# A change to a kernel

A Trainium2 kernel in raw Bass. Each change is traced through the code before it is run; then its result is given, and at the end why.

## The inputs

The reference program's inputs, by name, type and shape:

~~~text
x: float32 [8, 128, 128]
cond_1024: float32 [8, 128]
fside_Bx1x1024x16_0: float32 [8, 1, 128, 16]
L0_cond_router_W: float32 [256, 8]
L0_cond_router_bias: float32 [8]
L0_cond_w1: float32 [128, 256]
L0_cond_w3: float32 [128, 256]
L0_cond_w2: float32 [256, 128]
L0_cond_W1e: float32 [8, 128, 128]
L0_cond_W2e: float32 [8, 128, 128]
L0_ffn_router_w: float32 [8, 128]
L0_ffn_w1: float32 [128, 1536]
L0_ffn_w2: float32 [1536, 128]
L1_cond_W_z: float32 [128, 128]
L1_cond_U_z: float32 [128, 128]
L1_cond_C_z: float32 [128, 128]
L1_cond_b_z: float32 [128]
L1_cond_W_r: float32 [128, 128]
L1_cond_U_r: float32 [128, 128]
L1_cond_C_r: float32 [128, 128]
L1_cond_b_r: float32 [128]
L1_cond_W: float32 [128, 128]
L1_cond_U: float32 [128, 128]
L1_cond_C: float32 [128, 128]
L1_cond_b: float32 [128]
L1_ffn_W1: float32 [8, 128, 512]
L1_ffn_b1: float32 [8, 512]
L1_ffn_W2: float32 [8, 512, 128]
L1_ffn_b2: float32 [8, 128]
L1_ffn_gate_w: float32 [128, 8]
L1_ffn_gate_b: float32 [8]
L1_ffn_temperature: float32 []
L2_cond_W: float32 [128, 128]
L2_cond_fc_bias: float32 [128]
L2_ffn_gate_w: float32 [128, 8]
L2_ffn_gate_b: float32 [8]
L2_ffn_w1: float32 [8, 128, 512]
L2_ffn_b1: float32 [8, 512]
L2_ffn_w2: float32 [8, 512, 128]
L2_ffn_b2: float32 [8, 128]
L3_cond_Wx: float32 [128, 128]
L3_cond_Wh: float32 [128, 128]
L3_cond_b: float32 [128]
L3_ffn_P_w: float32 [64, 128]
L3_ffn_U1: float32 [12, 64]
L3_ffn_U2: float32 [12, 64]
L3_ffn_U3: float32 [12, 64]
L3_ffn_W1: float32 [12, 512, 128]
L3_ffn_W2: float32 [12, 128, 512]
L3_ffn_b2: float32 [12, 128]
~~~

## The kernel

This version passes the check below. Parts that the changes do not touch are left out, as marked.

~~~python
from contextlib import ExitStack
import concourse.bass as bass
from concourse import mybir
F32 = mybir.dt.float32
F32R = mybir.dt.float32r
ALU = mybir.AluOpType
ACT = mybir.ActivationFunctionType
AX = mybir.AxisListType
P = 128
B, T, D = 8, 128, 128
CT = 32
CHUNKS = T // CT
N = CT * B
TILES = N // P
E = 8
E3 = 12
NR3 = 3
F = 512
Q = F // P
R = 16
DA = 64
LU = E * Q // 2
RSQRT2 = 0.5 ** 0.5
TILE_M = 32
L0_EARLY = "C0 C1 C2 C3 F0 F1 F2 F3 F4 F5 C4 C5".split()
L0_LATE = "C0 C1 C2 C3 C4 C5 F0 F1 F2 F3 F4 F5".split()
L0_UNITS = [("C", i, 0) for i in range(6)]
for k in range(1, CHUNKS):
    for u in L0_LATE if k == CHUNKS - 1 else L0_EARLY:
        L0_UNITS += [(u[0], int(u[1]), k if u[0] == "C" else k - 1)]
L0_UNITS += [("F", i, CHUNKS - 1) for i in range(6)]
HOLD = 4
MID_SLOT = 7
PACE = 4, 8, 20, 24, 28
REST_C = 4
GRU_SLOT = L0_UNITS.index(("F", 5, 0)) + 5
def layer_units(stream, k, first=0, last=LU):
    return [(stream, i, k) for i in range(first, last)]
UNITS = L0_UNITS[:-HOLD] + layer_units("A", 0) + L0_UNITS[-HOLD:]
UNITS += layer_units("B", 0, 0, LU - HOLD)
for k in range(1, CHUNKS):
    UNITS += layer_units("A", k) + layer_units("B", k - 1, LU - HOLD)
    UNITS += layer_units("B", k, 0, LU - HOLD if k < CHUNKS - 1 else LU)
SLOTS = len(UNITS) + 2
AT = {u: n for n, u in enumerate(UNITS)}
A_START = AT["A", 0, 0]
C3 = AT["A", 0, CHUNKS - 1]
SIG_SLOT = [AT["C", 5, k] + 5 for k in range(CHUNKS)]
SIG_SLOT[2] = AT["C", 5, CHUNKS - 1] + 1
SIG_LATE = SIG_SLOT[1]
GELU_AGAIN = AT["F", 5, 1]
W1_SLOTS = [AT[stream, i, k] for k in (1, 2) for stream, i in zip("AAABBB", (7, 10, 13, 6, 7, 10))]
SETS = {0: 2, 4: 2, 8: 2, 12: 1, 14: 1}
SET_ENDS = [i + 2 * experts - 1 for i, experts in SETS.items()]
SET_EXPERTS = {i + 2 * experts - 1: experts for i, experts in SETS.items()}
BIAS_LAG = 7
def unit(n):
    return UNITS[n] if 0 <= n < len(UNITS) else ("", 0, 0)
def fills_y(u):
    return u[0] in "CF" and u[:2] != ("C", 0) or u[0] in "AB" and u[1] in SET_ENDS
DOWNS = [n for n, u in enumerate(UNITS) if fills_y(u)]
def filled_by(stream, i, k):
    return DOWNS.index(AT[stream, min(end for end in SET_ENDS if end >= i), k])
def gru_steps(n):
    if n >= A_START:
        return [n - A_START + CT] if n - A_START < (CHUNKS - 1) * CT else []
    return []
def beat(n, quarter):
    g = 4 * (n - GRU_SLOT) + quarter
    if not GRU_SLOT <= n < A_START or g // 3 >= CT or g % 3 == 2:
# ... lines 71 to 77 stand in the diff
W2_LATE = 6
B2_STEP = 12
L3_WIDE = 8
AHEAD = [C3 + CT - 3 + j for j in range(E3 // 2)]
def x_early(n):
    stream, i, k = unit(n)
    return [("logits0", k)] if (stream, i) == ("A", 0) else [("logits1", k)] if (stream, i) == ("B", 0) else []
def x_mid(n):
    names = [(name, unit(n - lag)[2]) for name, lag, place in (
        ("c", 4, ("C", 5)), ("f", 4, ("F", 5)), ("logits", 5, ("C", 5)), ("sum0", BIAS_LAG, ("A", 0)),
        ("sum1", BIAS_LAG, ("B", 0))) if unit(n - lag)[:2] == place]
    return names
def x_late(n):
    names = [("mid", m) for m in range(3) if n == MID_SLOT + m // 2]
    names += [("zp", unit(n - 3)[2])] if unit(n - 3)[:2] == ("A", LU - 1) else []
    names += [("mid", 3)] if n == MID_SLOT + 4 else []
    names += [("score", 0)] if n == L3_SCORE else []
    return names
X = []
for n in range(SLOTS):
    X += x_early(n) + x_mid(n) + x_late(n)
L3_UPS = [(e, q) for e in range(L3_WIDE) for q in range(Q)]
L3_UPS += [(e, 2 * half + h) for half in range(2) for h in range(2) for e in range(L3_WIDE, E3)]
L3_STEPS_FIRST = (1 + L3_UPS.index((E3 - 1, 1))) // 3
M_PRO, M_L3 = 2, 2
Y_L3 = 2 * E3 // 4
def down_groups(c):
    groups = [(i, e, 4) for i in range(TILES) for e in range(0, E3, 4)]
    return groups[:-1] + [(TILES - 1, E3 - 4, 2), (TILES - 1, E3 - 2, 2)] if c == CHUNKS - 1 else groups
def m_of(*name):
    return M_PRO + X.index(name)
U0_L3 = len(UNITS)
Y0_L3 = len(DOWNS)
M0_L3 = M_PRO + len(X)
def routed(l, k):
    return 2 * k + l + 1 + ((l, k) == (1, CHUNKS - 1))
def at(start, n):
    return slice(start, start + n)
def made_by_act(n):
    return sum(stream in "FAB" or stream == "C" and i > 1 for stream, i, c in UNITS[:n + 1])
class OwnOrder:
    def __init__(self, engine, sem):
        self.engine, self.sem, self.n = engine, sem, 0
    def __call__(self, instruction):
        instruction.then_inc(self.sem, 1)
        self.n += 1
        self.engine.wait_ge(self.sem, self.n)
def adaln_ffn_program(nc, a, out):
    with ExitStack() as ctx:
# ... lines 127 to 137 left out
        earlier = sb("earlier", [P, E3, E3])
# ... lines 139 to 144 left out
        rnn_w = sb("rnn_w", [P, 2, D])
# ... lines 146 to 161 left out
        product = sb("product", [P, 2 * N])
        h3 = sb("h3", [P, B + T * B])
        xT = h3[:, B:]
        x3 = sb("x3", [P, T * B])
        x_in = x3[:, :].rearrange("p (b d) -> p b d", b=B)
        x1 = sb("x1", [P, T * B])
# ... lines 168 to 249 left out
        comb_x = sb("comb_x", [P, T * B // P * E])
# ... lines 251 to 267 left out
        def mix_places(l, c):
            if (l, c) == (0, 0):
                places = (x3[:, 0:2 * N], 2), (x3[:, 2 * N:], 2), (l3_cmp_a[:, 0:3 * N], 3), (z1m, 1)
# ... lines 271 to 290 left out
        ZR = psum("ZR")
# ... lines 292 to 308 left out
        gru_zr, gru_gates, gru_rh = sem("gru_zr"), sem("gru_gates"), sem("gru_rh")
# ... lines 310 to 325 left out
        rnn_pre, rnn_h = sem("rnn_pre"), sem("rnn_h")
# ... lines 327 to 362 left out
        late_loads += [
# ... lines 364 to 366 left out
            (rnn_w[:, 0, :], a["L3_cond_Wx"]),
            (rnn_w[:, 1, :], a["L3_cond_Wh"]),
# ... lines 369 to 381 left out
        def _(sp):
            x_by_step = a["x"].rearrange("b t d -> t b d")
            sp.dma_start(x_in[0:CT, :, :], x_by_step[0:CT, :, :]).then_inc(ld_x[0], 16)
            sp.dma_start(x_in[CT:T, :, :], x_by_step[CT:T, :, :]).then_inc(ld_x[1], 16)
# ... lines 386 to 442 left out
            load_w2(0, AT["A", 7, CHUNKS - 1] + 1)
            for third in (1, 2):
                load_w2(third, AT["A", LU - 1, CHUNKS - 1] + 1 + 3 * (third - 1))
# ... lines 446 to 477 left out
        def _(pool):
# ... lines 479 to 512 left out
            g = T * B // P - TILES
# ... lines 514 to 532 left out
            def gru_keep_of(step):
# ... lines 534 to 536 left out
                pool.wait_ge(gru_gates, 2 * step + 2)
# ... lines 538 to 550 left out
            for step in range(T):
# ... lines 552 to 554 left out
            pool.wait_ge(y_full, DOWNS.index(AT["F", 5, CHUNKS - 1]) + 1)
# ... lines 556 to 567 left out
                pool.wait_ge(l3_hid_hi, 2 * c + half + 1)
                nc.gpsimd.tensor_tensor(out=hid3[1][:, half, :], in0=gated[:, half, :], in1=hid3[0][:, half, :],
                                        op=ALU.subtract).then_inc(l3_hid_all, 1)
            for j in POOL_FIRST:
                scaled_low(0, j)
            for c in range(CHUNKS - 1):
                for half in range(2):
                    hidden_low(c, half)
                for j in range(E3 // 2):
                    scaled_low(c + 1, j)
            for half in range(2):
                hidden_low(CHUNKS - 1, half)
        @block.scalar
        def _(sc):
            sc.dma_start(l0_w13[:, 0, :], a["L0_cond_w1"]).then_inc(ld_w13[0], 16)
            sc.dma_start(l0_w13[:, 1, :], a["L0_cond_w3"]).then_inc(ld_w13[1], 16)
            sc.wait_ge(ident_made, 1)
            nc.scalar.activation(table[:, :], ident[:, 0:1], ACT.Tanh)
            def load_small(loads):
                for dst, src in loads:
                    sc.dma_start(dst, src).then_inc(ld_small, 16)
            sc.wait_ge(zeros, 1)
            load_small(small_loads[:9])
            def sigmoid_c():
                sc.wait_ge(m_free, M_PRO)
                nc.scalar.activation(sig_a[:, 0:T * B // P * E], score[:, 0:T * B // P * E], ACT.Sigmoid).then_inc(l0_sig, 1)
            def mid_copies(n):
                if n == MID_SLOT + 1:
                    m = bank_of("mid", 0)
                    sc.wait_ge(m_full, m_of("mid", 0) + 1)
                    nc.scalar.activation(l2_uT[:, :], m[:, 0:P], ACT.Copy)
                    nc.scalar.activation(l2_wT[:, :], m[:, P:2 * P], ACT.Copy).then_inc(m_free, 1)
                if n == MID_SLOT + 2:
                    m = bank_of("mid", 2)
                    sc.wait_ge(m_full, m_of("mid", 2) + 1)
                    sc.wait_ge(m_free, m_of("mid", 1) + 1)
                    nc.scalar.activation(b1T[:, :], m[:, 0:2 * E * Q], ACT.Copy)
                    nc.scalar.activation(l3_uT[:, :], m[0:DA, 256:256 + NR3 * E3], ACT.Copy).then_inc(m_free, 1)
                if n == MID_SLOT + 5:
                    sc.wait_ge(m_full, m_of("mid", 3) + 1)
                    sc.wait_ge(m_free, m_of("mid", 3))
                    nc.scalar.activation(l3_sT[:, :], bank_of("mid", 3)[:, 0:NR3 * E3], ACT.Copy).then_inc(m_free, 1)
            def gru_gates_of(step):
                sc.wait_ge(gru_zr, 2 * step + 1)
                nc.scalar.activation(zr_s[:, 1, :], HH[:, at(step % CT * B, B)], ACT.Tanh, scale=0.5).then_inc(gru_gates, 1)
                sc.wait_ge(gru_zr, 2 * step + 2)
                nc.scalar.activation(zr_s[:, 0, :], ZR[:, at(step % CT * B, B)], ACT.Tanh, scale=0.5).then_inc(gru_gates, 1)
            def gru_cand_of(step):
                sc.wait_ge(gru_hh, step + 1)
# ... lines 617 to 623 stand in the diff
                if (stream, i) == ("C", 1) or not stream:
                    return
                sc.wait_ge(u_full, n + 1)
                if (stream, i) == ("C", 0):
                    nc.scalar.activation(act[:, :], U[n % 2][:, :], ACT.Tanh, scale=0.5).then_inc(e_full, 1)
                elif stream == "C":
                    nc.scalar.activation(gated[:, n % 4, :], U[n % 2][:, :], ACT.Gelu).then_inc(ga_full, 1)
                elif stream == "F":
                    nc.scalar.activation(relu[:, i % 2, :], U[n % 2][:, :], ACT.Relu).then_inc(relu_done, 1)
                else:
                    for h in range(2):
                        col = (stream == "B") * E * Q + 2 * i + h
                        last = nc.scalar.activation(gated[:, n % 4, h * N:(h + 1) * N], U[n % 2][:, h * N:(h + 1) * N],
                                                    ACT.Gelu, bias=b1T[:, col:col + 1])
                    last.then_inc(ga_full, 1)
            def square_l0(n):
                stream, i, k = unit(n)
                if stream == "F":
                    sc.wait_ge(relu_done, k * 6 + i + 1)
                    nc.scalar.activation(gated[:, n % 4, :], relu[:, i % 2, :], ACT.Square).then_inc(ga_full, 1)
            def sigmoid_l0(n):
                if n in SIG_SLOT:
                    sc.wait_ge(m_free, m_of("logits", SIG_SLOT.index(n)) + 1)
                    nc.scalar.activation(sig_a[:, 0:TILES * E], score[:, 0:TILES * E], ACT.Sigmoid).then_inc(l0_sig, 1)
            def table_of(func):
                nc.scalar.activation(table[:, :], ident[:, 0:1], func)
            def softmax_tanh(count, n, r=R12):
                sc.wait_ge(soft_gap, count)
                nc.scalar.activation(r[1][:, 0:n], r[5][:, 0:n], ACT.Tanh, scale=0.5).then_inc(soft_tanh, 1)
            def routing(n):
                for l, stream in enumerate("AB"):
                    if unit(n - 1)[:2] == (stream, 0):
                        softmax_tanh(routed(l, unit(n - 1)[2]), TILES * E)
                if n == L3_SCORE + 2:
                    softmax_tanh(2 * CHUNKS, TILES * NR3 * E3, R3)
            def l2_input(n):
                if unit(n - 4)[:2] == ("A", LU - 1):
                    k = unit(n - 4)[2]
                    sc.wait_ge(pre_full, k + 1)
                    nc.scalar.activation(l2_in[:, :], bank_of("zp", k)[:, 0:N], ACT.Gelu).then_inc(l2_gelu, 1)
            def scaled_first_high(j):
                sc.wait_ge(weighted_full, j + 1)
                sc.wait_ge(u_full, AT["B", 2 * j + 1, CHUNKS - 1] + 1)
                nc.scalar.activation(scaled[0][:, 2 * j:2 * j + 2, :].rearrange("p e n -> p (e n)"), l3_weighted[:, j % 2, :],
                                     ACT.Copy).then_inc(scaled_hi, 1)
            def l3_high(n):
                if n - 1 in AHEAD:
                    scaled_first_high(AHEAD.index(n - 1))
                if n in W1_SLOTS:
# ... lines 673 to 702 left out
                        load_small(small_loads[9:])
                    if quarter == 3 and n == 1:
                        sigmoid_c()
                    if quarter == 3 and n not in (SIG_LATE, SIG_SLOT[2]):
                        sigmoid_l0(n)
                    if quarter == 3 and n != SIG_LATE:
                        square_l0(n)
                    if quarter == 3 and n == A_START - 1:
                        table_of(ACT.Gelu)
            for n in range(A_START, SLOTS):
                steps, rnn = gru_steps(n), rnn_steps(n)
                for step in steps:
                    gru_gates_of(step)
                    gru_cand_of(step)
                for step in rnn[:1]:
                    rnn_step(step)
                l2_input(n)
                hidden(n)
                l3_high(n - 1)
                for step in rnn[1:]:
                    rnn_step(step)
                sigmoid_l0(n)
                routing(n)
                square_l0(n)
            for n in range(SLOTS, AHEAD[-1] + 3):
                if n - 2 in AHEAD:
                    scaled_first_high(AHEAD.index(n - 2))
            def idle(*_):
                pass
            def scaled_high(c, j):
                sc.wait_ge(weighted_full, c * (E3 // 2) + j + 1)
                nc.scalar.activation(scaled[0][:, 2 * j:2 * j + 2, :].rearrange("p e n -> p (e n)"), weighted[:, j % 2, :],
                                     ACT.Copy).then_inc(scaled_hi, 1)
            def l3(c, step, route_next):
                for half in range(2):
                    for s in range(L3_STEPS_FIRST, E3 * Q // 3) if half else range(L3_STEPS_FIRST):
                        step(s)
                        if s == 7 and route_next:
                            softmax_tanh(2 * CHUNKS + c + 2, TILES * NR3 * E3, R3)
                    sc.wait_ge(u_full, U0_L3 + c * 2 + half + 1)
                    sc.wait_ge(y_full, Y0_L3 + c * Y_L3)
                    nc.scalar.activation(gated[:, half, :], U[half][:, :], ACT.Gelu).then_inc(l3_hid, 1)
                    sc.wait_ge(l3_hid, 2 * c + half + 1)
                    nc.scalar.activation(hid3[0][:, half, :], gated[:, half, :], ACT.Copy).then_inc(l3_hid_hi, 1)
                n = 0
                for j in range(E3 // 2 + 1):
                    for q in range(4 if j < E3 // 2 else 0):
                        n += 1
                        if n % 3 != 0:
# ... lines 752 to 760 stand in the diff
                sc.dma_start(out[(TILES - 1) * (P // CT) + b, T - CT:T, :],
                             acc_a[b * CT:(b + 1) * CT, TILES - 1, :]).then_inc(out_last, 16)
        @block.vector
        def _(dve):
            own = OwnOrder(dve, dve_own)
            v = nc.vector
            def tt(out, in0, in1, op):
                return v.tensor_tensor(out=out, in0=in0, in1=in1, op=op)
            def ts(out, in0, s1, op0, s2=None, op1=None):
                if op1 is None:
                    return v.tensor_scalar(out, in0, s1, None, op0)
                return v.tensor_scalar(out, in0, s1, s2, op0, op1)
            def stt(out, in0, scalar, in1, op0, op1):
                return v.scalar_tensor_tensor(out=out, in0=in0, scalar=scalar, in1=in1, op0=op0, op1=op1)
            def grp(t, g, n):
                return t[:, 0:g * n].rearrange("p (g n) -> p g n", g=g)
            def over(t, g, n):
                return t[:, 0:g].unsqueeze(2).to_broadcast([P, g, n])
            def by_tile(bank):
                return bank[:, 0:TILES * D].rearrange("p (i d) -> p i d", i=TILES)
            def pairs(t, g, n):
                return t[:, 0:g * n * n].rearrange("p (g a b) -> p g a b", g=g, a=n)
            def not_less(scores, g, n, least):
                s = grp(scores, g, n)
                return tt(pairs(least, g, n), s.unsqueeze(2).to_broadcast([P, g, n, n]),
                          s.unsqueeze(3).to_broadcast([P, g, n, n]), ALU.is_ge)
            def rank_compare(scores, g, n, room, parts=range(3)):
                least, both = [pairs(t, g, n) for t in room]
                if 0 in parts:
                    own(not_less(scores, g, n, room[0]))
                if 1 in parts:
                    own(tt(least, least, earlier[:, 0:n, 0:n].unsqueeze(1).to_broadcast([P, g, n, n]), ALU.mult))
                if 2 in parts:
                    own(tt(both, least, least.rearrange("p g a b -> p g b a"), ALU.subtract))
            def rank_mask_top(g, n, room, r=R12, parts=range(2)):
                score, sig_a, sig_b, rank, mask, gap, top, den = r
                limit = limits[:, 0:E] if n == E else limits[:, E:]
                if 0 in parts:
                    own(v.tensor_reduce(out=grp(rank, g, n), in_=pairs(room[1], g, n), axis=AX.X, op=ALU.add))
                if 1 in parts:
                    own(tt(grp(mask, g, n), grp(rank, g, n), limit.unsqueeze(1).to_broadcast([P, g, n]), ALU.is_lt))
            def softmax_gaps(g, n, r=R12):
                score, sig_a, sig_b, rank, mask, gap, top, den = r
                own(v.tensor_reduce(out=top[:, 0:g], in_=grp(score, g, n), axis=AX.X, op=ALU.max))
                tt(grp(gap, g, n), grp(score, g, n), over(top, g, n), ALU.subtract).then_inc(soft_gap, 1)
            def softmax_terms(count, g, n, r=R12):
                m = g * n
                score, sig_a, sig_b, rank, mask, gap, top, den = r
                dve.wait_ge(soft_tanh, count)
                own(ts(sig_b[:, 0:m], sig_a[:, 0:m], -1.0, ALU.mult, 1.0, ALU.add))
# ... lines 811 to 827 left out
            def gru_reset(step):
                h = h_of(step - 1)
                dve.wait_ge(gru_gates, 2 * step + 1)
# ... lines 831 to 851 left out
            v.tensor_copy(xT[:, 0:N].rearrange("d (t b) -> d b t", b=B),
                          ZR[:, 0:N].rearrange("d (b t) -> d b t", b=B)).then_inc(x_first, 1)
            for i in range(2):
                dve.wait_ge(x_turned, i + 2)
                x_part(i, at(CT, T - CT)).then_inc(x_rest, 1)
# ... lines 857 to 868 left out
            v.tensor_copy(h3[:, 0:B], condT[:, :]).then_inc(set_up, 1)
            GX = T * B // P
# ... lines 871 to 1019 left out
            def weigh(n):
# ... lines 1021 to 1026 left out
                by_expert = [t[:, cols].rearrange("p (e i t) -> p e i t", i=TILES, t=P) for t in (product, Y[j % 2])]
                tt(by_expert[0], by_expert[1], mix_of(l, k, first, SET_EXPERTS[i]), ALU.mult).then_inc(y_free, 1)
                dve.wait_ge(y_free, j + 1)
            def add_weighed(n, part):
                stream, i, k = unit(n)
                l, x = int(stream == "B"), chunk_of(x1, k)
                ends = i == LU - 1
                ins = tt(chunk_of(x3, k) if ends and l else x, x, product[:, at(part * N, N)], ALU.add)
# ... lines 1035 to 1056 left out
            LAST_ADDS = [(LU - 1, 3, weigh), (LU - 1, 3, add_first)]
# ... lines 1058 to 1065 left out
            def layer_sums(n):
                stream, i, k = unit(n - 3)
                if (stream, i) == ("A", LU - 1):
# ... lines 1069 to 1071 left out
                if (stream, i) == ("A", LU - 1):
# ... lines 1073 to 1116 left out
            def l3_gather(c):
                dve.wait_ge(rnn_h, (c + 1) * CT)
                v.tensor_copy(l3_in.rearrange("p (b t) -> p b t", b=B),
                              h3[:, at(c * N + B, N)].rearrange("p (t b) -> p b t", b=B)).then_inc(l3_ready, 1)
            def l3_residual(c):
                dve.wait_ge(summed[1], c + 1)
                v.tensor_copy(x3_c.rearrange("p (b t) -> p b t", b=B),
                              x3[:, at(c * N, N)].rearrange("p (t b) -> p b t", b=B)).then_inc(l3_ready, 1)
# ... lines 1125 to 1234 left out
            def l3(c, route_next):
                m0, y0 = M0_L3 + c * M_L3, Y0_L3 + c * Y_L3
                own(v.tensor_copy(mix2[:, :, :], comb[:, :].rearrange("p (i r e) -> p i r e", i=TILES, r=NR3)[:, :, 1, :]))
                if route_next and c:
                    l3_gather(c + 1)
                if route_next:
                    l3_scores(m0, M[1])
                    l3_compare()
                    l3_mask()
                    softmax_terms(2 * CHUNKS + 2 + c, GR, E3, R3)
                    softmax_combine(GR, E3, comb, R3)
                for e in range(W2_LATE, E3 if c == 0 else 0):
                    w2_low(e)
                sums = m0 + 1 if route_next else m0
                dve.wait_ge(m_full, sums + 1)
                if c:
                    dve.wait_ge(out_done, c * (B * 16))
                v.tensor_copy(acc_a[:, :, :], by_tile(M[0])).then_inc(m_free, 1)
                dve.wait_ge(m_free, sums + 1)
                if route_next:
                    l3_residual(c + 1)
                    l3_weights(c + 1)
                for j, (i, e0, count) in enumerate(down_groups(c)):
                    dve.wait_ge(y_full, y0 + j + 1)
                    for e4 in range(count):
                        e = e0 + e4
                        ins = stt(acc_a[:, i, :], Y[j % 2][:, e4 * D:(e4 + 1) * D], mix2[:, i, e:e + 1], acc_a[:, i, :],
                                  ALU.mult, ALU.add)
                        if e4 < count - 1:
                            own(ins)
                        else:
                            ins.then_inc(y_free, 1)
                            dve.wait_ge(y_free, y0 + j + 1)
                    late = int(c == CHUNKS - 2)
                    if route_next and j >= late:
                        l3_scale(c + 1, j - late)
                if c == CHUNKS - 2:
                    l3_scale(c + 1, E3 // 2 - 1)
            for c in range(CHUNKS):
                l3(c, c < CHUNKS - 1)
        @block.tensor
        def _(pe):
            def mm(out, lhsT, rhs, start=True, stop=True, shared=False):
# ... lines 1278 to 1284 left out
            def tmm(out, lhsT, rhs, start=True, stop=True, shared=False):
                cols = lhsT.shape[-1]
                if width == whole:
                    return mm(out, lhsT, rhs, start, stop, shared)
                for col in range(0, cols, width):
                    part = at(col, min(width, cols - col))
                    last = mm(out[part, :], lhsT[:, part], rhs, start, stop, shared)
# ... lines 1292 to 1296 left out
            def mm3(out, lhsT, rhs, first, last, shared=False):
                mm(out, lhsT[0], rhs[0], first, False, shared)
                mm(out, lhsT[1], rhs[0], False, False, shared)
                return mm(out, lhsT[0], rhs[1], False, last, shared)
# ... lines 1301 to 1308 left out
            def keep_busy(products):
                for _ in range(products):
                    mm(HH[:, 0:P], ident[:, :], ident[:, :])
# ... lines 1312 to 1314 left out
            for b in range(B):
                last = nc.tensor.transpose(ZR[:, at(b * CT, CT)], x_in[0:CT, b, :], ident[0:CT, 0:CT])
            last.then_inc(x_turned, 1)
            keep_busy(4)
            def turn_rest():
                pe.wait_ge(ld_x[1], 16)
                for i in range(2):
                    for b in range(4):
                        last = nc.tensor.transpose(Y[i][:, b * T:(b + 1) * T], x_in[:, 4 * i + b, :], ident[:, :])
                    last.then_inc(x_turned, 1)
            def router_c():
                pe.wait_ge(ld_first, 16 * FIRST)
                pe.wait_ge(consts, 4)
                tmm(M[0][:, 0:B], cond[:, :], ident[0:B, 0:B])
                tmm(M[0][:, B:B + 3 * E + 1], ones_row[:, 0:P], rows[:, :])
                tmm(M[0][:, 64:64 + E], l0f_rw_in[:, :], ident[0:E, 0:E]).then_inc(m_full, 1)
                pe.wait_ge(x_rest, 2)
                rows_again = [l0_rw[:, half, :].unsqueeze(1).to_broadcast([P, P // E, E]) for half in range(2)]
                for i in range(T * B // P):
                    tmm(M[1][:, at(i * E, P)], xT[:, i * P:(i + 1) * P], rows_again[0])
                pe.wait_ge(set_up, 1)
                last = tmm(M[1][:, at(T * B // P * E, P)], cond_tok[:, :], rows_again[1])
                last.then_inc(m_full, 1)
            def bank(*name):
                wait_m(m_of(*name))
                return bank_of(*name)
            def later_set_up():
                pe.wait_ge(ld_small, 16 * SMALL)
                m = bank("mid", 0)
                turn(m[:, 0:P], l2_v[:, :])
                turn(m[:, P:2 * P], l2_w_in[:, :]).then_inc(m_full, 1)
                m = bank("mid", 1)
                pe.wait_ge(set_up, 2)
                tmm(m[0:40, 0:3 * D], cond_tok[:, 0:40], gru_c[:, :]).then_inc(m_full, 1)
            def address_set_up():
                m = bank("mid", 2)
                tmm(m[:, 0:2 * E * Q], b1_in[:, :], ident[0:2 * E * Q, 0:2 * E * Q])
                tmm(m[0:DA, 256:256 + NR3 * E3], l3_u_in[:, :], ident[0:NR3 * E3, 0:NR3 * E3]).then_inc(m_full, 1)
            def score_set_up():
                pe.wait_ge(m_free, m_of("mid", 2) + 1)
                m = bank("mid", 3)
                tmm(m[:, 0:NR3 * E3], l3_p_in[:, :], l3_uT[:, :]).then_inc(m_full, 1)
            def gru_inputs(chunk):
                for g, bank in ((0, ZR[:, 0:N]), (1, HH[:, 0:N]), (2, HH[:, N:2 * N])):
                    tmm(bank, pair_w[:, g * D:(g + 1) * D].bitcast(F32), sel_pair[:, :].bitcast(F32), g != 2, False, True)
                    tmm(bank, gru_w[:, g, :], x1[:, at(chunk * N, N)], False, False, True)
            def gru_gates_of(step):
                if step == 0:
                    pe.wait_ge(gru_scaled, 1)
                else:
                    pe.wait_ge(gru_h, step)
                if step == 0:
                    pe.wait_ge(pair_ready, 1)
                if step % CT == 0:
                    pe.wait_ge(m_free, m_of("f", step // CT) + 1)
                    gru_inputs(step // CT)
                h = h_states[:, at((step - 1) % CT * B, B)]
                for g in (1, 0):
                    tmm((ZR, HH)[g][:, at(step % CT * B, B)], gru_u[:, g, :], h, False, False, True).then_inc(gru_zr, 1)
            def gru_cand_of(step):
# ... lines 1375 to 1388 stand in the diff
                    pe.wait_ge(silu_done, k + 1)
                elif (stream, i) == ("C", 1):
                    pe.wait_ge(gd_full, k + 1)
                else:
                    pe.wait_ge(ga_full, made_by_act(n))
            def project(n, halves=(0, 1)):
                stream, i, k = unit(n)
                if not stream:
                    return
                if 0 in halves:
                    project_waits(n)
                for h in halves:
                    u = U[n % 2][:, h * N:(h + 1) * N]
                    if stream in "AB":
                        cols = at((2 * i + h) % Q * P, P)
                        last = tmm(u, up[stream == "B"][:, i // 2, cols], (l1_x, l2_x)[stream == "B"][:, :])
                    elif stream == "F":
                        last = tmm(u, l0f_up[:, at((2 * i + h) * P, P)], c0[k % 2][:, :])
                    else:
                        w = l0_w13[:, i, h * P:(h + 1) * P] if i < 2 else l0_up[:, 2 * (i - 2) + h, :]
                        last = tmm(u, w, xT[:, k * N:(k + 1) * N])
                if 1 in halves:
                    last.then_inc(u_full, 1)
            def project_waits(n):
                stream, i, k = unit(n)
                if n in (0, 1):
                    pe.wait_ge(ld_w13[n], 16)
                if n == 0:
                    pe.wait_ge(x_first, 1)
                if n == 2:
                    pe.wait_ge(ld_l0, 16 * L0_LOADS)
                if (stream, i, k) == ("F", 0, 0):
                    pe.wait_ge(ld_l0f, 16 * L0F_LOADS)
                if (stream, i) == ("F", 0):
                    pe.wait_ge(m_free, m_of("c", k) + 1)
                if (stream, i) == ("A", 0):
                    pe.wait_ge(l1_split, 2 * (k + 1))
                if (stream, i) == ("B", 0):
                    pe.wait_ge(m_free, m_of("zp", k) + 1)
                if stream in "AB" and (i, k) == (0, 0):
                    pe.wait_ge(ld_up[stream == "B"], 16 * (E // 2))
                if n >= 2:
                    wait_hidden(n - 2)
            def down_layer(n):
                stream, i, k = unit(n)
                j = filled_by(stream, i, k)
                cols = at(i // 2 % 2 * N if i < 12 else 0, N)
                pe.wait_ge(ga_full, made_by_act(n))
                if i in SETS:
# ... lines 1438 to 1520 left out
            def l2_pre(n):
                if unit(n - 4)[:2] == ("A", LU - 1):
# ... lines 1523 to 1525 left out
            def l2_inner(n):
                if unit(n - 3)[:2] == ("A", LU - 1):
                    k = unit(n - 3)[2]
                    m, x = bank("zp", k), x1[:, at(k * N, N)]
                    tmm(m[:, 0:N], pair_w[:, 3 * D:].bitcast(F32), sel_pair[:, :].bitcast(F32), True, False, True)
                    pe.wait_ge(summed[0], k + 1)
                    tmm(m[:, 0:N], l2_wT[:, :], x, False, False, True)
                    tmm(m[:, N:], l2_v[:, :], x, False, True, True).then_inc(m_full, 1)
            def idle(*_):
                pass
            def l3_scores(c, idx, bank, product):
                pe.wait_ge(l3_ready, 2 * c + 1)
                wait_m(idx)
                for i in range(TILES):
                    last = product(bank[:, i * NR3 * E3:(i + 1) * NR3 * E3], l3_in[:, i * P:(i + 1) * P], l3_sT[:, :])
                last.then_inc(m_full, 1)
            def l3_first(n):
                if n == L3_SCORE:
                    l3_scores(0, m_of("score", 0), bank_of("score", 0), tmm)
            for n in range(A_START):
                if n == GRU_SLOT:
                    use_columns(tiled)
                for quarter in range(4):
                    gates, cand_step = beat(n, quarter)
                    if gates is not None:
                        gru_gates_of(gates)
                    if cand_step is not None:
                        gru_cand_of(cand_step)
                    if quarter < 2:
                        project(n, (quarter,))
                    else:
                        if quarter == 2:
                            sums_l0(n)
                        down(n - 2, (quarter - 2,))
                if n == 0:
                    turn_rest()
                if n == 1:
                    router_c()
                if n == MID_SLOT:
                    later_set_up()
                if n == MID_SLOT + 1:
                    address_set_up()
                if n == MID_SLOT + 4:
                    score_set_up()
            for n in range(A_START, SLOTS):
                rnn = rnn_steps(n)
                for step in gru_steps(n):
                    gru_gates_of(step)
                logits(n)
                project(n)
                for step in gru_steps(n):
                    gru_cand_of(step)
                for step in rnn[:1]:
                    if step % CT == 0:
                        rnn_inputs(step // CT, tmm)
                    rnn_step(step, tmm)
                sums_l0(n)
                layer_bias(n)
                l2_pre(n)
                down(n - 2)
                for step in rnn[1:]:
                    rnn_step(step, tmm)
                l2_inner(n)
                l3_first(n)
            def l3(c, step, route_next):
                m0, y0 = M0_L3 + c * M_L3, Y0_L3 + c * Y_L3
                for n, (e, q) in enumerate(L3_UPS, 1):
                    if e % 2 == q == 0:
                        if c:
                            pe.wait_ge(scaled_all, (c - 1) * (E3 // 2) + len(POOL_FIRST) + e // 2 + 1)
                        else:
                            pe.wait_ge(*low_of(e // 2))
                    last = mm3(U[q // 2][:, q % 2 * N:(q % 2 + 1) * N], [w[:, e, q * P:(q + 1) * P] for w in l3_up],
                               [x[:, e, :] for x in scaled], e == q % 2 == 0, e == E3 - 1, True)
                    if q % 2 == 1 and e == E3 - 1:
                        last.then_inc(u_full, 1)
                    if n % 3 == 0:
                        step(n // 3 - 1)
                    if n == 8 and route_next:
                        l3_scores(c + 1, m0, M[1], mm)
                pe.wait_ge(l3_ready, 2 * c + 2)
                wait_m(m0 + 1 if route_next else m0)
                pe.wait_ge(third_ready, c + 1)
                for i in range(TILES):
                    mm(M[0][:, i * D:(i + 1) * D], dwT_third[:, i * P:(i + 1) * P], l3_b2[:, :], True, False)
                    last = mm(M[0][:, i * D:(i + 1) * D], x3_c[:, i * P:(i + 1) * P], ident[:, :], False, True)
                last.then_inc(m_full, 1)
                n = 0
                for j, (i, e0, count) in enumerate(down_groups(c)):
                    pe.wait_ge(y_free, y0 + j - 1)
                    if c == i == 0:
                        pe.wait_ge(w2_split, e0 + count)
                    for q in range(2 * Q):
                        hid, w = (hid3[0], (0, 1)) if q < Q else (hid3[1], (0,))
                        if j == 0 and q % 2 == 0:
                            pe.wait_ge(l3_hid_hi if q < Q else l3_hid_all, 2 * c + q % Q // 2 + 1)
                        b = q % Q
                        hid = hid[:, b // 2, (b % 2) * N + i * P:(b % 2) * N + (i + 1) * P]
                        for side in w:
                            last = mm(Y[j % 2][:, 0:count * D].rearrange("p (e d) -> p e d", e=count), hid,
                                      l3_dn[side][:, at(e0, count), b, :], q == side == 0, q == 2 * Q - 1)
                        if q == 2 * Q - 1:
                            last.then_inc(y_full, 1)
                        if q % 2 == 1:
                            n += 1
# ... lines 1631 to 1640 stand in the diff
        "L1_cond_U_z", "L1_cond_C_z", "L1_cond_b_z", "L1_cond_W_r", "L1_cond_U_r", "L1_cond_C_r", "L1_cond_b_r",
        "L1_cond_W", "L1_cond_U", "L1_cond_C", "L1_cond_b", "L1_ffn_W1", "L1_ffn_b1", "L1_ffn_W2", "L1_ffn_b2",
        "L1_ffn_gate_w", "L1_ffn_gate_b", "L1_ffn_temperature", "L2_cond_W", "L2_cond_fc_bias", "L2_ffn_gate_w",
        "L2_ffn_gate_b", "L2_ffn_w1", "L2_ffn_b1", "L2_ffn_w2", "L2_ffn_b2", "L3_cond_Wx", "L3_cond_Wh", "L3_cond_b",
        "L3_ffn_P_w", "L3_ffn_U1", "L3_ffn_U2", "L3_ffn_U3", "L3_ffn_W1", "L3_ffn_W2", "L3_ffn_b2"]
def kernel(**inputs):
    import numpy as np
    import concourse.bacc as bacc
    from concourse.bass_utils import run_bass_kernel_spmd
    nc = bacc.Bacc("TRN2", target_bir_lowering=False, num_devices=1, dynamic_dma_scratch_size=1024)
    arrays, aps = {}, {}
    for name in _INS:
        arr = np.atleast_1d(np.ascontiguousarray(inputs[name]))
        arrays[name + "_dram"] = arr
        aps[name] = nc.dram_tensor(name + "_dram", arr.shape, F32, kind="ExternalInput").ap()
    out = nc.dram_tensor("out_dram", (B, T, D), F32, kind="ExternalOutput").ap()
    adaln_ffn_program(nc, aps, out)
    result = run_bass_kernel_spmd(nc, [arrays], core_ids=[0])
    return result.results[0]["out_dram"]
~~~

## The check

Each version is built for the chip and then run in the instruction-level simulator with its race detector on. The run must end, and the outputs must be finite and agree with the reference within bounds. A version can fail by a data race, a semaphore race, a deadlock, NaN or inf, wrong values, a read of memory that it has not written, or a refusal by the build. The simulator fills memory that was never written with NaN and refuses most reads of bytes that still belong to an earlier tile.

## Change 1, to the kernel above

~~~diff
--- before.py
+++ after.py
@@ -71,7 +71,11 @@
         return None, None
     return (g // 3, None) if g % 3 == 0 else (None, g // 3)
 def rnn_steps(n):
-    return [2 * (n - C3), 2 * (n - C3) + 1] if C3 <= n < C3 + CT else []
+    if C3 - CT <= n < C3:
+        return [n - (C3 - CT)]
+    return [CT + 2 * (n - C3), CT + 2 * (n - C3) + 1] if C3 <= n < C3 + CT else []
+def rnn_place(step):
+    return at((N if step // CT % 2 == 0 else 0) + step % CT * B, B)
 L3_SCORE, L3_DW = [C3 + CT // 2 + i for i in (0, 8)]
 W2_SLOTS = [C3 + CT // 2 + i for i in (-4, -3, -2, -1, 6, 7, 8, 9, 10, 11, 12, 13)]
 POOL_FIRST = [0, 1, 2, 4]
@@ -617,7 +621,7 @@
                 nc.scalar.activation(cand, HH[:, at(N + step % CT * B, B)], ACT.Tanh).then_inc(gru_cand, 1)
             def rnn_step(step):
                 sc.wait_ge(rnn_pre, step + 1)
-                nc.scalar.activation(h3[:, at((step + 1) * B, B)], ZR[:, at(step % CT * B, B)], ACT.Tanh,
+                nc.scalar.activation(h3[:, at((step + 1) * B, B)], ZR[:, rnn_place(step)], ACT.Tanh,
                                      bias=rnn_b[:, 0:1]).then_inc(rnn_h, 1)
             def hidden(n):
                 stream, i, k = unit(n)
@@ -752,9 +756,9 @@
                             step(16 + n - n // 3 - 1)
                     if route_next and j:
                         scaled_high(c + 1, j - 1)
-            for c in range(2):
-                l3(c, lambda s, c=c: rnn_step((c + 2) * CT + s), True)
-            l3(2, idle, True)
+            l3(0, lambda s: rnn_step((CHUNKS - 1) * CT + s), True)
+            for c in (1, 2):
+                l3(c, idle, True)
             l3(CHUNKS - 1, idle, False)
             sc.wait_ge(y_free, Y0_L3 + CHUNKS * Y_L3 + 1)
             for b in range(P // CT // 2, P // CT):
@@ -1375,14 +1379,19 @@
                 pe.wait_ge(gru_rh, step + 1)
                 tmm(HH[:, at(N + step % CT * B, B)], gru_u[:, 2, :], rh[:, :], False, False, True).then_inc(gru_hh, 1)
             def rnn_inputs(c, product):
-                if c:
-                    pe.wait_ge(rnn_h, c * CT)
+                if c == 1:
+                    pe.wait_ge(rnn_h, CT)
+                    pe.wait_ge(gru_gates, 2 * T)
+                if c == 2:
+                    pe.wait_ge(rnn_h, 2 * CT)
+                if c == 3:
+                    pe.wait_ge(rnn_h, 3 * CT)
                 pe.wait_ge(summed[1], c + 1)
-                product(ZR[:, 0:N], rnn_w[:, 0, :], x3[:, at(c * N, N)], True, False, True)
+                product(ZR[:, at(N if c % 2 == 0 else 0, N)], rnn_w[:, 0, :], x3[:, at(c * N, N)], c % 2 == 1, False, True)
             def rnn_step(step, product):
                 if step:
                     pe.wait_ge(rnn_h, step)
-                product(ZR[:, at(step % CT * B, B)], rnn_w[:, 1, :], h3[:, at(step * B, B)], False, False, True).then_inc(rnn_pre, 1)
+                product(ZR[:, rnn_place(step)], rnn_w[:, 1, :], h3[:, at(step * B, B)], False, False, True).then_inc(rnn_pre, 1)
             def wait_hidden(n):
                 stream, i, k = unit(n)
                 if (stream, i) == ("C", 0):
@@ -1631,10 +1640,10 @@
                             if n % 3 != 0:
                                 step(16 + n - n // 3 - 1)
             pe.wait_ge(w1_split, E3)
-            for c in range(2):
-                rnn_inputs(c + 2, mm)
-                l3(c, lambda s, c=c: rnn_step((c + 2) * CT + s, mm), True)
-            l3(2, idle, True)
+            rnn_inputs(CHUNKS - 1, mm)
+            l3(0, lambda s: rnn_step((CHUNKS - 1) * CT + s, mm), True)
+            for c in (1, 2):
+                l3(c, idle, True)
             l3(CHUNKS - 1, idle, False)
 _INS = ["x", "cond_1024", "fside_Bx1x1024x16_0", "L0_cond_router_W", "L0_cond_router_bias", "L0_cond_w1", "L0_cond_w3",
         "L0_cond_w2", "L0_cond_W1e", "L0_cond_W2e", "L0_ffn_router_w", "L0_ffn_w1", "L0_ffn_w2", "L1_cond_W_z",
~~~

### Trace

1. The diff, in order.
 - `rnn_steps`: one step per slot in C3-CT..C3-1, then two per slot from step CT. `rnn_place` puts even chunks in columns N..2N-1 and odd chunks in 0..N-1 of PSUM bank `ZR`.
 - ACT `rnn_step`: reads `ZR[:, rnn_place(step)]`, writes `h3`, uses `rnn_pre` and `rnn_h`.
 - ACT tail: only `l3(0, ...)` carries rnn steps, those of chunk 3. c = 1 and 2 are idle.
 - PE `rnn_inputs`: waits per chunk on `rnn_h`, with `gru_gates` at 2*T for c = 1; new columns; start is true only for odd c.
 - PE `rnn_step`: new columns.
 - PE tail: `rnn_inputs(CHUNKS - 1, mm)` and the matching step lambda.

2. Slot numbers. N = 32*8 = 256, CHUNKS = 4, LU = 8*4/2 = 16, HOLD = 4. As offsets from A_START:
 - A0 is at 0..15, the four held L0 units at 16..19, B0 units 0..11 at 20..31.
 - A1 is at 32..47, the last four of B0 at 48..51, B1 0..11 at 52..63.
 - A2 is at 64..79, the last four of B1 at 80..83, B2 0..11 at 84..95.
 - A3 is at 96..111, the last four of B2 at 112..115, B3 at 116..131.
 So C3 is offset 96 and C3-CT is offset 64.

3. Step coverage. Offset 64 gives step 0 and offset 95 gives step 31. Offset 96 gives 32, 33; offset 112 gives 64, 65; offset 127 gives 94, 95. The L3 pass of c = 0 covers 96 + s. Its halves run s from 0 to E3*Q//3 - 1 = 15. The down loop calls `step(16 + n - n // 3 - 1)` for n up to 24 on ACT: n = 1 gives 16, n = 23 gives 16+23-7-1 = 31. All 128 steps appear once, and ACT and PE go through the same step numbers. The count closes.

4. Do the written bits of `ZR` come out right? At offset 64, `gru_steps` gives 64+32 = 96, so `gru_gates_of(96)` runs first on PE and calls `gru_inputs(3)`. Its first `ZR[:, 0:N]` product has start = True. The Trainium skill's PSUM page says such a product clears the bits of the whole 2 KiB bank on the quadrants it writes. Then `rnn_inputs(0, tmm)` writes `ZR[:, 256:512]` with start False: the bits are clear, so it overwrites, and each `rnn_step` adds. Both use the same `tmm`. For c = 1, start True on 0..255 clears the bank again. Data stays and chunk 0 is already read, because `rnn_h` >= 32 is waited on. Chunk 2 then finds clear bits in the upper half. Chunk 3 has start True after `rnn_h` >= 96. The accumulation closes.

5. May chunk 1 overwrite GRU columns 0..255? `pe.wait_ge(gru_gates, 2 * T)` asks for 256. ACT adds two per step over 128 steps, and the last step, 127, runs at offset 95, before ACT's offset 96. PE issued those gates earlier too. The wait is reachable and covers the last z read.

6. Does a bank conflict arise between GRU and rnn chunk 0? At offsets 64..95 PE issues gates r and z, `project(n)`, the candidate product, then the rnn product into `ZR`. The candidate waits for `gru_rh`, and `gru_reset` needs `gru_gates` only at `2 * step + 1`, the r value. ACT's z read, `nc.scalar.activation(zr_s[:, 0, :], ZR[:, ...])`, increments to `2 * step + 2`. No printed PE wait of that slot covers that value: `rnn_h` >= step reaches back to ACT's slot n-1, and `project(n)` waits on work of slot n-2. A PE write at columns 256 and up can therefore coincide with an ACT read in the same bank. The columns are disjoint, so no byte is shared, and the overlap depends on timing. It stays a possible fault.

7. Are the x3 inputs ready for each chunk? `rnn_inputs` keeps `pe.wait_ge(summed[1], c + 1)`. The value counts finished chunks of layer B: `l3_residual(c)` waits for the same c + 1 before copying the final `x3` chunk. The increment itself, after `ends = i == LU - 1`, is in omitted lines.
 - c = 0 at offset 64 needs 1. B0 unit 15 is at offset 51, and its `down(n - 2)` with the sums is a few slots later. Reachable.
 - c = 1 at offset 96 needs 2. B1 unit 15 is at offset 83. Reachable.
 - c = 2: step 64 satisfies `step % CT == 0`, so the PE loop at offset 112 calls `rnn_inputs(2, tmm)` and waits for `summed[1]` >= 3. B2 unit 15 sits at offset 115.

8. Can anything fulfil that third count while PE stands at offset 112? `ends` requires i == 15, so the closing add of chunk 2 follows the weighing of unit ("B", 15, 2). That weighing reads `Y`, filled by PE's down products of that unit. `project(n)` for it is at PE slot offset 115 and `down(n - 2)` is at offset 117, both behind the wait in the one PE instruction stream. At offset 112, of the last four of B2, only ("B", 12, 2) has been projected, and `down(n - 2)` of that slot is still ahead as well. DVE waits for `y_full`, PE waits for DVE: a closed cycle on every schedule.

9. Did the old placement have this problem? It put steps 32.. at offset 112, needing count 2 (B1 unit 15 at offset 83), and chunk 2 after the whole slot loop, past B3. The move of chunk 2 from after SLOTS into offset 112 makes the wait unmeetable. The same order shows on ACT: `rnn_step(64)` waits for `rnn_pre` >= 65 before `hidden(n)` of offset 112, so ACT also stops.

10. Chunk 3 at the tail needs `summed[1]` >= 4, after B3 is issued in the slot loop. Reachable by itself, but PE never arrives. In L3, `l3_gather` waits for `(c + 1) * CT`, which those steps would have supplied.

11. Ranking. The possible PE/ACT overlap in bank `ZR` comes earlier in time, but depends on the schedule and touches different columns. The wait for `summed[1]` >= 3 at offset 112 depends on PE work of offsets 115 to 117 and cannot be met on any schedule. The forecast is a hang, with the bank conflict as the runner-up.

Verdict before the run: it deadlocks (chance of passing: 4 in 100).

### Result

The version failed with a data race.

~~~text
PsumBankConflict: PSUM bank conflict (core 0): PE WRITE(ZR) and the earlier Activation READ(ZR) both use PSUM bank 6, partitions 0-31, and nothing orders them: the earlier instruction is Activation instruction #520 and engine PE is only synchronized with Activation instructions through #519.
Prior Instruction I-2196 : ACT Activation wait:S[gru_zr]>=194 out=[dt.float32@zr_s_set:[[16, 128], [1, 8]]] in=[dt.float32@ZR_set:[[512, 128], [1, 8]], 0, 0.5, 0] func=ActivationFunctionType.Tanh  update:S[gru_gates]++1
Current Instruction I-9217 :  PE Matmult wait:S[l2_summed]>=1 out=[dt.float32@ZR_set+256:[[512, 32], [1, 256]]] in=[dt.float32@x3_set:[[1024, 128], [1, 256]], dt.float32@rnn_w_set:[[256, 128], [1, 32]]] start_tensor_calc=False stop_tensor_calc=False tile_size=(128, 32) tile_position=(0, 0) 
~~~

## Trying a fix

Step 6 found it: `gru_zr`>=194 marks step 96's z read, #520; PE holds only #519 when `rnn_inputs(0)` writes `ZR`. PE needs `gru_gates` there, and `rnn_h` before the next gates' write. Step 8's cycle needs chunk 2 later, from offset 122, three steps a slot.

~~~diff
--- before.py
+++ after.py
@@ -74,5 +74,8 @@
     if C3 - CT <= n < C3:
         return [n - (C3 - CT)]
-    return [CT + 2 * (n - C3), CT + 2 * (n - C3) + 1] if C3 <= n < C3 + CT else []
+    if C3 <= n < C3 + CT // 2:
+        return [CT + 2 * (n - C3), CT + 2 * (n - C3) + 1]
+    late = 2 * CT + 3 * (n - C3 - 26)
+    return list(range(late, min(late + 3, 3 * CT))) if n >= C3 + 26 else []
 def rnn_place(step):
     return at((N if step // CT % 2 == 0 else 0) + step % CT * B, B)
@@ -1373,4 +1376,6 @@
                     pe.wait_ge(m_free, m_of("f", step // CT) + 1)
                     gru_inputs(step // CT)
+                if step > T - CT:
+                    pe.wait_ge(rnn_h, step - (T - CT))
                 h = h_states[:, at((step - 1) % CT * B, B)]
                 for g in (1, 0):
@@ -1586,4 +1591,6 @@
                     gru_cand_of(step)
                 for step in rnn[:1]:
+                    if step < CT:
+                        pe.wait_ge(gru_gates, 2 * (T - CT + step) + 2)
                     if step % CT == 0:
                         rnn_inputs(step // CT, tmm)
~~~

Each z read now precedes the recurrent write, and each recurrent read precedes the next gate write, so bank `ZR` is ordered both ways. Chunk 2 fills offsets 122 to 132, ending at step 95, after the down products of offset 117. Left-out lines leave two risks: the load wait for `rnn_w`, needed 32 slots sooner, and what DVE needs before it raises `summed[1]`, at offset 122 and in the tail. A pass is likelier than not. Chance of passing: 64 in 100.

The patched version passed the check.

The pass confirms the patches together; no run tested a hunk alone, so step 8's cycle stays unrun, and the patched version was not run on a chip. It cures the fault with real waits, giving up the z read's overlap with the recurrent write and chunk 2's start at offset 112. The `rnn_h` wait also holds the r product into `HH`; before `g == 0` would suffice. The forecast's two risks, guesses at left-out lines, did not show.

## Why change 1 failed

The rule comes from the PSUM page and the message: two engines' accesses to one bank and quadrant need an order, even at disjoint columns. Before the change the recurrence began at offset 96, one slot after the last GRU gates, likely held back by `l1_split` in `project_waits`.

A run on a chip could go wrong: the page reports `PSUM_COLLISION` and wrong read data for such a pair. Whether the two overlap depends on timing (not run).

The trace in hindsight. Step 6 found the exact pair and then weakened it: "the overlap depends on timing. It stays a possible fault." Step 11 repeated this and ranked it below the hang, as if the checker needed an actual overlap. A missing order suffices, and offset 64 precedes offset 112. The printed `sc.wait_ge(gru_zr, 2 * step + 2)` and DVE's `dve.wait_ge(gru_gates, 2 * step + 1)` already showed the gap.

Step 6 also missed the reverse pair: the z product of step 97 waits for `gru_h`, not for ACT's read of rnn step 0. No run reported that pair. Step 5's wait for 256 holds but comes only with chunk 1.

The cycle in step 8 recounts correctly, though the line that raises `summed[1]` is left out, and it was not run, since the race stopped the check first.

To carry over. When a change puts new accesses into a PSUM bank in use, check that every two accesses by different engines to one bank and quadrant are ordered, whatever their columns; here each PE write of either recurrence must come after ACT's last read for the other. Rank an unordered pair by where the program first reaches it, ahead of a later certain hang.
